# A change to a kernel

A Trainium2 kernel in raw Bass. Each change is traced through the code before it is run; then its result is given, and at the end why.

## The inputs

From the reference program:

~~~python
kernel_name = 'mk_seq_preln_d2_jaxref_r4_0e266a'
~~~

The reference program's inputs, by name, type and shape:

~~~text
L0_attn_x: float32 [1, 4096, 256]
L0_attn_Wk: float32 [64, 256]
L0_attn_Wv: float32 [64, 256]
L0_attn_Wq: float32 [64, 256]
L0_attn_fast_alpha: float32 []
L0_attn_slow_alpha: float32 []
L0_attn_nm_w1: float32 [128, 64]
L0_attn_nm_b1: float32 [128]
L0_attn_nm_w2: float32 [64, 128]
L0_attn_nm_b2: float32 [64]
L0_attn_ir_w1: float32 [64, 256]
L0_attn_ir_b1: float32 [64]
L0_attn_ir_w2: float32 [1, 64]
L0_attn_ir_b2: float32 [1]
L0_attn_pw: float32 [3, 256]
L0_attn_Wo: float32 [256, 64]
L0_attn_norm_w: float32 [64]
L0_ffn_w_router: float32 [256, 8]
L0_ffn_w1: float32 [8, 256, 1024]
L0_ffn_b1: float32 [8, 1024]
L0_ffn_w2: float32 [8, 1024, 256]
L0_ffn_b2: float32 [8, 256]
L1_attn_time_decay: float32 [256]
L1_attn_time_first: float32 [256]
L1_attn_W_tm: float32 [256, 768]
L1_attn_g1: float32 [256]
L1_attn_b1: float32 [256]
L1_attn_tmk: float32 [1, 1, 256]
L1_attn_tmv: float32 [1, 1, 256]
L1_attn_tmr: float32 [1, 1, 256]
L1_attn_W_cm: float32 [256, 1024]
L1_attn_W_cp: float32 [1024, 256]
L1_attn_g2: float32 [256]
L1_attn_b2: float32 [256]
L1_attn_cmk: float32 [1, 1, 256]
L1_attn_cmr: float32 [1, 1, 256]
L1_ffn_w1_w: float32 [1024, 256]
L1_ffn_w1_s: float32 [1024]
L1_ffn_w2_w: float32 [1024, 256]
L1_ffn_w2_s: float32 [1024]
L1_ffn_h1_w: float32 [1024, 1024]
L1_ffn_h1_s: float32 [1024]
L1_ffn_h2_w: float32 [1024, 1024]
L1_ffn_h2_s: float32 [1024]
L1_ffn_w3_w: float32 [256, 1024]
L1_ffn_w3_s: float32 [256]
~~~

## The kernel

This version passes the check below. Parts that the changes do not touch are left out, as marked.

~~~python
import math
import concourse.bass as bass
from concourse import mybir
from contextlib import ExitStack
S, D, DS, HID, NE = 4096, 256, 64, 1024, 8
CH = 128
NC = S // CH
KT = D // 128
BT = 512
NB = S // BT
CPB = BT // CH
PJ = 3 * DS + 3
# ... lines 13 to 51 left out
def build(nc, A):
    fp32, f32r, i32, u32 = mybir.dt.float32, mybir.dt.float32r, mybir.dt.int32, mybir.dt.uint32
    ALU, ACT, AX = mybir.AluOpType, mybir.ActivationFunctionType, mybir.AxisListType
    ds = bass.ds
    ctx = ExitStack()
    with ctx:
# ... lines 58 to 65 left out
            return ctx.enter_context(nc.psum_tensor(name, [128, 512], fp32))
        shapes = (("w1", D, HID), ("w2", D, HID), ("h1", HID, HID), ("h2", HID, HID), ("w3", HID, D))
        WORDS = sum(r * c for _, r, c in shapes)
        raw_d = nc.dram_tensor("ffn_copy", (WORDS,), fp32, kind="Internal").ap()
        raw, o = {}, 0
        for n, rows, cols in shapes:
            raw[n] = raw_d[o:o + rows * cols].rearrange("(r c) -> r c", c=cols)
            o += rows * cols
        hw_d = nc.dram_tensor("hidden_weight_blocks", (2 * NP7, 128, 4 * 512), fp32, kind="Internal").ap()
        hw_rows = hw_d.rearrange("i p (k n) -> i p k n", n=512)
        hsrc, o = {}, 2 * D * HID
        for n in ("h1", "h2"):
            hsrc[n] = A["ffn"][o:o + HID * HID].rearrange("(r c) -> r c", c=HID)
            o += HID * HID
        def quarter(layer, out_half, in_half):
            h = hsrc[("h1", "h2")[layer]]
            return h[in_half * 512:(in_half + 1) * 512, out_half * 512:(out_half + 1) * 512].rearrange("(k p) n -> p k n", p=128)
        x_tok_d = A["x"].rearrange("o (c p) d -> p (o c) d", p=CH)
        z1_d = nc.dram_tensor("z1_by_expert", (NE * S, ZW), fp32, kind="Internal").ap()
        x2_d = nc.dram_tensor("tokens_behind_spare_rows", (TT + S, D), fp32, kind="Internal").ap()
        x2_blocks = x2_d[TT:TT + S, :].rearrange("(b c p) d -> b p c d", c=CPB, p=CH)
        def sb(name, shape, dt=fp32, to=None):
            return (to or ctx).enter_context(nc.sbuf_tensor(name, shape, dt))
        def f32(ap):
            return ap.bitcast(fp32)
        ident = sb("ident", [128, 128])
        one_m = sb("one_m", [128, 128])
        slotz = sb("slotz", [128, NC, 2], i32)
        tiles0 = sb("tiles0", [1, NE + 1], i32)
        own0 = sb("own0", [1, NE], i32)
        small = sb("small", [128, 16, NC])
        sc8 = sb("sc8", [128, 8])
        NV = 15
        (W_, U_, TMK, TMV, TMR, G1, B1, G2, B2, CMK, CMR, QMK, QMV, QMR, QCK) = range(NV)
        QCR = NV
        vec = sb("vec", [128, NV + 1, KT])
# ... lines 102 to 108 stand in the diff
        Z1 = sb("Z1", [128, NC, ZW], to=pz)
        st1 = sb("st1", [128, KT, HID], to=pz)
        st2 = sb("st2", [128, HID // 128, D], to=pz)
        OH = sb("OH", [128, NC, 2, NE], to=pz)
        SF = sb("SF", [128, NC, 2], to=pz)
        LG = sb("LG", [128, NC, NE], to=pz)
        cnt8 = sb("cnt8", [128, 4, NE], to=pz)
        spare = sb("spare_rows", [128, 2], to=pz)
        iota8 = sb("iota8", [128, CPB, NE], to=pz)
        pa = ctx.enter_context(ExitStack())
        PR = sb("PR", [128, NC, 200], to=pa)
        NU = sb("NU", [DS, S], to=pa)
        wcat = sb("wcat", [128, KT, PJ], to=pa)
        wvi = sb("wvi", [128, KT, 2 * DS], to=pa)
        sw = sb("small_weights", [128, SWC], to=pa)
        sw_ = {n: sw[r0:r1, c0:c1] for n, r0, r1, c0, c1 in SW}
        nm1T, nm2T, ir2T, woT, normw = sw_["nm1T"], sw_["nm2T"], sw[:, IR2:IR2 + 1], sw_["woT"], sw_["normw"]
        b_ir1, b_nm1, b_nm2 = sw[:, BIR:BIR + 1], sw_["b_nm1"], sw_["b_nm2"]
        wroT = sw_["wroT"].rearrange("p (k n) -> p k n", k=KT)
        woN = sb("woN", [2 * DS, D], to=pa)
        scal = sb("scal", [128, 3], to=pa)
        st = sb("st", [128, NC, 6], to=pa)
        mv = sb("mv", [128, NC, 2], to=pa)
        zT = sb("zT", [128, 2, KT, BT], to=pa)
        vgT = sb("vgT", [128, BT], to=pa)
        hT = sb("hT", [128, BT], to=pa)
        maskL = sb("maskL", [128, 2, 2, 128], to=pa)
        maskQ = sb("maskQ", [128, 2, 128], to=pa)
        pw_s = sb("pw_s", [128, 2, 132], to=pa)
        lam = sb("lam", [128, 2], to=pa)
        rev = sb("rev", [128, 2], to=pa)
        beta = sb("beta", [128, 2], to=pa)
        blam = sb("blam", [128, 2], to=pa)
        alC = sb("alC", [128, 2], to=pa)
        state = sb("state", [128, 2, DS], to=pa)
        st2f = st2[:, :, :].rearrange("p k d -> p (k d)")
# ... lines 145 to 147 left out
        X = st2f[:, 1024:2048].rearrange("p (a b c d n) -> p a b c d n", a=2, b=2, c=2, d=2)
# ... lines 149 to 161 left out
        big = sb("big", [128, NC, DS], to=pa)
# ... lines 163 to 171 left out
        iota_i = mask[:, :, :].bitcast(i32)
        thr_i = sb("thr_i", [128, S // TT], i32, to=pa)
        tok_i = sb("tok_i", [128, NC + 2], i32, to=pa)
# ... lines 175 to 178 left out
        ckb = sb("ckb", [128, 2, CK], i32, to=pa)
        zero = sb("zero", [128, 4 * ZW], to=pa)
        ge = sb("ge", [128, CPB * NE + 3 * CPB], to=pa)
        B = [bank(f"bank{i}") for i in range(8)]
        XL = 4
        XP = (0, CPB, 2 * CPB, 4 * CPB, NC)
# ... lines 185 to 215 left out
        ck_ld, ck_st = [sem(f"check_loaded_{q}") for q in range(2)], sem1("check_taken")
        assert WORDS == NC * 128 * CK
# ... lines 218 to 234 left out
        def _(sp):
# ... lines 236 to 266 left out
            sp.wait_ge(pp_ps, NC)
# ... lines 268 to 273 left out
        EARLY = (NB - 4) * CPB
        first_bank = (4, 1)
        TURNS = NC // 2
        LAST = NB - 1
        bank_in_turns = dict(gate=5, back=5, o=7, out=(5, 7), z=(7, 7), logits=5, ranks=7)
        bank_behind = dict(gate=0, back=1, o=2, out=(3, 4), z=(0, 1), logits=2, ranks=3)
        def bank_of(b, item):
            return (7, 6) if (b, item) == (LAST - 1, "z") else (bank_behind if b == LAST else bank_in_turns)[item]
        def block_of(u, parity, lag):
            b = (u - lag) // 2
            return b if u % 2 == parity and u >= lag and b < NB else None
        def scatter(pool, b, lo, hi):
            pool.wait_ge(sl_rdy, b + 1)
            for i in range(lo, hi):
                c, n = b * CPB + i // 2, i % 2
                pool.indirect_dma_start(z1_d, bass.IndirectOffsetOnAxis(slotz[:, c, n:n + 1].bitcast(u32), 0),
                                        Z1[:, c, :], None).then_inc(scat, 16)
        @block.gpsimd
        def _(pool):
            go = Steps(pool, p_st)
            go(nc.gpsimd.memset(ident[:, :], 0.0))
            nc.gpsimd.memset(one_m[:, :], 1.0)
            go(nc.gpsimd.memset(tri[:, :], 1.0))
            go(nc.gpsimd.affine_select(out=ident[:, :], in_=ident[:, :], compare_op=ALU.not_equal, fill=1.0,
                                       base=0, pattern=[[-1, 128]], channel_multiplier=1))
            go(nc.gpsimd.affine_select(out=tri[:, :], in_=tri[:, :], compare_op=ALU.is_gt, fill=0.0,
                                       base=0, pattern=[[1, 128]], channel_multiplier=-1))
            nc.gpsimd.iota(thr_i[:, :], pattern=[[TT, S // TT]], base=0, channel_multiplier=0)
            nc.gpsimd.iota(tok_i[:, 0:NC], pattern=[[CH, NC]], base=TT, channel_multiplier=1)
            nc.gpsimd.iota(tok_i[:, NC:NC + 2], pattern=[[128, 2]], base=0, channel_multiplier=1)
            go(nc.gpsimd.iota(iota_i[:, :, :], pattern=[[0, CPB], [1, NE]], base=0, channel_multiplier=0))
            nc.gpsimd.tensor_copy(thr[:, :], thr_i[:, :])
            nc.gpsimd.tensor_copy(Z1[:, :, TOK], tok_i[:, 0:NC])
            nc.gpsimd.tensor_copy(spare[:, :], tok_i[:, NC:NC + 2])
            go(nc.gpsimd.tensor_copy(iota8[:, :, :], iota_i[:, :, :]))
            nc.gpsimd.memset(sc8[:, :], 0.0).then_inc(consts, 1)
# ... lines 310 to 316 stand in the diff
                load_words(q, q)
            def turn(t):
                for j in range(2):
                    c = t * 2 + j
                    pool.wait_ge(kqt_rdy, c + 1)
                    if t >= 2:
                        pool.wait_ge(pp_ps, c - 3)
                    nc.gpsimd.tensor_tensor(KQT[:, t % 2, j, 3, :], KQT[:, t % 2, j, 2, :], lamr[:, :],
                                            ALU.mult).then_inc(lq_rdy, 1)
                    if c + 2 < NC:
                        load_words(c + 2, j)
            def hidden_sums(n):
                if n == 0:
                    pool.wait_ge(hw_cp, 16 * 2 * NP7)
                else:
                    pool.wait_ge(hw_add, 16 * 4 * n)
                to, more = ((W_S3, None), (W_S1, None), (W_S2, W_S1), (W_S4, W_S2))[n]
                for layer in range(2):
                    source = quarter(layer, 1, 0) if more is None else hw_rows[layer * NP7 + more]
                    for k in (0, 2):
                        pool.dma_start(hw_rows[layer * NP7 + to][:, k:k + 2, :], source[:, k:k + 2, :],
                                       accum_op=ALU.add).then_inc(hw_add, 16)
            turn(0)
            for u in range(2 * NB + 5):
                if u + 1 < TURNS:
                    turn(u + 1)
                if 0 <= u - (TURNS - 4) < 4:
                    hidden_sums(u - (TURNS - 4))
                b = block_of(u, 1, 7)
                if b == 0:
                    pool.wait_ge(bulk, BULK)
                if b is not None:
                    scatter(pool, b, 0, CPB)
                b = block_of(u, 0, 8)
                if b is not None and b < NB - 1:
                    scatter(pool, b, CPB, 2 * CPB)
            scatter(pool, LAST, 0, 2)
        @block.vector
        def _(dve):
            V = nc.vector
            go = steps.on(dve)
            def blk(b):
                return slice(b * CPB, (b + 1) * CPB)
            def ln_stats(cs):
                for c in range(cs.start, cs.stop):
                    if c in XP:
                        dve.wait_ge(ld_x[XP.index(c)], 16)
                    last = V.bn_stats(st[:, c, :], x_tok[:, c, :])
                go(last)
                for c in range(cs.start, cs.stop):
                    last = V.bn_aggr(mv[:, c, :], st[:, c, :])
                go(last)
            def variances_of(cs):
                V.tensor_scalar(small[:, T0, cs], mv[:, cs, 1], 1e-5, None, ALU.add).then_inc(sq_rdy, 1)
            def deviations(cs, group):
                dve.wait_ge(sq_done, group)
                go(V.reciprocal(small[:, RSTD, cs], small[:, T0, cs]))
            def z_rows(b):
                for c in range(b * CPB, (b + 1) * CPB):
# ... lines 376 to 382 stand in the diff
                al = scal[:, m:m + 1]
                go(V.tensor_scalar(beta[:, m:m + 1], al, -1.0, 1.0, ALU.mult, ALU.add))
                V.memset(pw_s[:, m, 0:1], 0.0)
                go(V.tensor_tensor_scan(pw_s[:, m, 1:129], al.broadcast_to([128, 128]), ident[:, :], 0.0,
                                        ALU.mult, ALU.add))
                V.tensor_copy(maskQ[:, m, :], pw_s[:, m, 0:128])
                V.tensor_copy(rev[:, m:m + 1], pw_s[:, m, 128:129])
                V.tensor_scalar(maskL[:, m, 1, :], pw_s[:, m, 0:128], beta[:, m:m + 1], None,
                                ALU.mult).then_inc(mk_rdy, 1)
            groups = [slice(0, CPB), slice(CPB, 2 * CPB), slice(2 * CPB, 4 * CPB), slice(4 * CPB, NC)]
            ln_stats(groups[0])
            variances_of(groups[0])
            deviations(groups[0], 1)
            z_rows(0)
            ln_stats(groups[1])
            variances_of(groups[1])
            dve.wait_ge(mk_ps, 1)
            for m in range(2):
                V.tensor_copy(maskL[:, m, 0, :], B[4][:, m * 128:(m + 1) * 128])
                V.tensor_copy(lamr[half[m], :], B[6][half[m], 128 * (m + 1):128 * (m + 2)]).then_inc(mk_cp, 1)
                go(V.tensor_copy(lam[:, m:m + 1], B[6][:, m:m + 1]))
                V.tensor_scalar(alC[:, m:m + 1], B[6][:, 2 + m:3 + m], scal[:, m:m + 1], None, ALU.mult).then_inc(mk_out, 1)
                go(V.tensor_tensor(blam[:, m:m + 1], beta[:, m:m + 1], lam[:, m:m + 1], ALU.mult))
            deviations(groups[1], 2)
            z_rows(1)
            ln_stats(groups[2])
            variances_of(groups[2])
            def importance(b):
                dve.wait_ge(pj_ps, 2 * b + 3)
                V.tensor_scalar(small[:, US, blk(b)], B[3 if b < NB - 1 else 5][:, 400:400 + CPB], scal[:, 2:3], 0.0, ALU.add,
                                ALU.is_gt).then_inc(us_out, 1)
            def projected(b, h):
                dve.wait_ge(pj_ps, 2 * b + (h + 1))
                V.tensor_copy(PR[:, b * CPB + 2 * h:b * CPB + 2 * h + 2, 0:PJ],
                              B[(3, 5)[h]][:, 0:400].rearrange("p (j n) -> p j n", j=2)[:, :, 0:PJ]).then_inc(pj_out, 1)
            def neuron_rows(b):
                dve.wait_ge(nu_ps, b + 1)
                V.tensor_scalar(NU[:, b * BT:(b + 1) * BT], B[7][0:DS, :], b_nm2[:, :], None, ALU.add).then_inc(nu_out, 1)
            def key_sums(b):
                dve.wait_ge(kq2_rdy, b + 1)
                V.tensor_reduce(small[:, RK, blk(b)], big[:, 0:CPB, :], AX.X, ALU.add)
                V.tensor_reduce(small[:, RQ, blk(b)], big[:, CPB:2 * CPB, :], AX.X, ALU.add).then_inc(kq2_out, 1)
                dve.wait_ge(pj_out, 2 * b + 2)
                go(V.tensor_tensor(big[:, 2 * CPB:3 * CPB, :], PR[:, blk(b), pj(0)], PR[:, blk(b), pj(2 * DS)], ALU.mult))
                go(V.tensor_reduce(small[:, QKD, blk(b)], big[:, 2 * CPB:3 * CPB, :], AX.X, ALU.add))
# ... lines 428 to 441 left out
            def token_weights():
                key_norms(slice(EARLY, NC), 6)
# ... lines 444 to 502 left out
            def apply(t, p, n):
                for j in range(2):
                    inv = inverse(p, j)
                    x_ = X[:, p, j, :, :, :].rearrange("p a m d -> p (a m d)")
# ... lines 507 to 515 left out
                        V.tensor_copy(x_, B[2 + j][:, 0:256]).then_inc(ap_rdy, 1)
                    else:
                        V.tensor_tensor(x_[half[1]], x_[half[1]], B[2 + j][half[1], 0:256], ALU.subtract).then_inc(ap_rdy, 1)
            def rows_w(t, p, j):
                c = t * 2 + j
                dve.wait_ge(w_ps, c + 1)
                V.tensor_tensor(Wb[:, j, :].rearrange("p (m n) -> p m n", m=2), X[:, p, j, 0, :, :],
                                B[6][:, 256:384].rearrange("p (m n) -> p m n", m=2), ALU.subtract).then_inc(w_rdy, 1)
            def next_state(t, j):
                c = t * 2 + j
                dve.wait_ge(pp_ps, c + 1)
                for m in range(2):
                    last = V.scalar_tensor_tensor(state[half[m], m, :], state[half[m], m, :], alC[half[m], m:m + 1],
                                                  B[6][half[m], 384 + m * DS:384 + (m + 1) * DS], ALU.mult, ALU.add)
                last.then_inc(f_rdy, 1)
            def partial_outputs(t, j):
                c = t * 2 + j
                k_, v_ = PR[:, c, pj(0)], PR[:, c, pj(DS)]
                by = lambda s_: small[:, s_, c:c + 1]
                from_fast, from_slow = B[6][:, 0:DS], B[6][:, DS:2 * DS]
                V.tensor_scalar(k_, from_fast, by(T0), None, ALU.mult).then_inc(po_st, 1)
                V.scalar_tensor_tensor(v_, from_fast, -0.5, v_, ALU.mult, ALU.add).then_inc(po_st, 1)
                dve.wait_ge(po_st, c * 5 + 1)
                V.scalar_tensor_tensor(k_, from_slow, by(T2), k_, ALU.mult, ALU.add).then_inc(po_st, 1)
                dve.wait_ge(po_st, c * 5 + 2)
                V.scalar_tensor_tensor(v_, from_slow, -0.5, v_, ALU.mult, ALU.add).then_inc(pp_rdy, 1)
            def rest_of_outputs(t, j):
                c = t * 2 + j
                k_ = PR[:, c, pj(0)]
                by = lambda s_: small[:, s_, c:c + 1]
                dve.wait_ge(po_st, c * 5 + 3)
                V.scalar_tensor_tensor(k_, Wb[:, j, 0:DS], by(T1), k_, ALU.mult, ALU.add).then_inc(po_st, 1)
                dve.wait_ge(po_st, c * 5 + 4)
                V.scalar_tensor_tensor(k_, Wb[:, j, DS:2 * DS], by(T3), k_, ALU.mult, ALU.add).then_inc(po_st, 1)
                dve.wait_ge(f_rdy, c + 2)
            def new_state(t, j):
# ... lines 552 to 562 stand in the diff
                V.tensor_scalar(small[:, NG_, blk(b)], small[:, UN, blk(b)], 1.0 / (1.0 + 1e-6), LOGIT, ALU.mult,
                                ALU.is_gt).then_inc(ng_rdy, 1)
            def neuron_steps(b):
                dve.wait_ge(gc_rdy, b + 1)
                go(V.scalar_tensor_tensor(bN, B[bank_of(b, "gate")][0:DS, :], 0.1, NU[:, b * BT:(b + 1) * BT], ALU.mult, ALU.mult))
            def neurons(b):
                q = b % 2
                first = 0.0 if b == 0 else nsT[0:DS, 1 - q, BT - 1:BT]
                V.tensor_tensor_scan(nsT[0:DS, q, :], aN, bN, first, ALU.mult, ALU.add).then_inc(ns_rdy, 1)
                dve.wait_ge(ns_rdy, b + 1)
            def outputs(b):
                dve.wait_ge(po_st, 5 * CPB * (b + 1))
                dve.wait_ge(nst_ps, b + 1)
                if b >= 1:
                    dve.wait_ge(ot_ps, b)
                for j in range(CPB):
                    c = b * CPB + j
                    last = V.scalar_tensor_tensor(ot[:, j, :], B[bank_of(b, "back")][:, j * CH:j * CH + DS], small[:, P2, c:c + 1],
                                                  PR[:, c, pj(0)], ALU.mult, ALU.add)
                last.then_inc(o_rdy, 1)
            def mean_squares(b):
                dve.wait_ge(os_rdy, b + 1)
                go(V.tensor_reduce(small[:, RO, blk(b)], ts, AX.X, ALU.add))
                V.tensor_scalar(small[:, RO, blk(b)], small[:, RO, blk(b)], 1.0 / DS, 1e-6, ALU.mult,
                                ALU.add).then_inc(ro_rdy, 1)
            def out_scale(b):
                dve.wait_ge(ro_d, b + 1)
                go(V.reciprocal(small[:, RO, blk(b)], small[:, RO, blk(b)]))
            def residual(b, h):
                dve.wait_ge(wo_ps, 2 * b + h + 1)
                for n in range(2):
                    c = b * CPB + 2 * n + h
                    last = V.scalar_tensor_tensor(x_tok[:, c, :], B[bank_of(b, "out")[h]][:, n * D:(n + 1) * D],
                                                  small[:, RO, c:c + 1], x_tok[:, c, :], ALU.mult, ALU.add)
                last.then_inc(x1_rdy, 1)
            def stats(b):
# ... lines 599 to 618 left out
            def choose(b, n):
                src, m_ = ((LG[:, blk(b), :], M1), (lg2[:, :, :], M2))[n]
                which = (Z1[:, blk(b), WHO], small[:, UN, blk(b)])[n]
                go(V.tensor_reduce(small[:, m_, blk(b)], src, AX.X, ALU.max))
                if n == 1:
                    V.tensor_tensor(ge[:, GS], small[:, M2, blk(b)], small[:, M1, blk(b)], ALU.subtract).then_inc(ge_rdy, 1)
                go(V.tensor_tensor(pick[:, :, :], src, bc(small[:, m_, blk(b)]), ALU.is_equal))
                go(V.scalar_tensor_tensor(pick[:, :, :], pick[:, :, :], -64.0, iota8[:, :, :], ALU.mult, ALU.add))
                go(V.tensor_reduce(which, pick[:, :, :], AX.X, ALU.min))
                go(V.tensor_tensor(OH[:, blk(b), n, :], pick[:, :, :], bc(which), ALU.is_equal))
                if n == 0:
                    V.tensor_tensor(three(ge[:, GA]), src, bc(small[:, M1, blk(b)]), ALU.subtract)
                    go(V.scalar_tensor_tensor(lg2[:, :, :], OH[:, blk(b), 0, :], -3e38, LG[:, blk(b), :], ALU.mult, ALU.add))
                else:
                    go(V.tensor_tensor(mask[:, :, :], OH[:, blk(b), 0, :], OH[:, blk(b), 1, :], ALU.add))
                    for c in range(CPB - 1):
                        go(V.tensor_tensor(seen[:, b % 2, c + 1, :], seen[:, b % 2, c, :], mask[:, c, :], ALU.add))
                    V.tensor_tensor(seen[:, (b + 1) % 2, 0, :], seen[:, b % 2, CPB - 1, :], mask[:, CPB - 1, :],
                                    ALU.add).then_inc(rk_rdy, 1)
                    dve.wait_ge(rk_rdy, b + 1)
            GA, GS, GD, GF = slice(0, CPB * NE), *(slice(CPB * (NE + n), CPB * (NE + n + 1)) for n in range(3))
            def gates(b):
                dve.wait_ge(ge_d, b + 1)
                go(V.tensor_reduce(ge[:, GD], three(ge[:, GA]), AX.X, ALU.add))
                go(V.reciprocal(ge[:, GF], ge[:, GD]))
                go(V.tensor_tensor(Z1[:, blk(b), GL], ge[:, GF], ge[:, GS], ALU.mult))
                go(V.tensor_tensor(Z1[:, blk(b), DG], ge[:, GF], Z1[:, blk(b), GL], ALU.subtract))
            def take_ranks(b):
                dve.wait_ge(rk_ps, b + 1)
                rank = B[bank_of(b, "ranks")][:, 64:64 + CPB * NE].rearrange("p (c o e) -> p c o e", o=1, e=NE).broadcast_to([128, CPB, 2, NE])
                V.tensor_tensor(rkoh[:, :, :, :], OH[:, blk(b), :, :], rank, ALU.mult).then_inc(rk_tk, 1)
            def places(b):
                dve.wait_ge(rk_tk, b + 1)
                go(V.tensor_reduce(SF[:, blk(b), :], rkoh[:, :, :, :], AX.X, ALU.add))
                V.tensor_copy(slotz[:, blk(b), :], SF[:, blk(b), :]).then_inc(sl_rdy, 1)
            def at(u, parity, lag, stage, *args):
                b = block_of(u, parity, lag)
                if b is not None:
                    stage(b, *args)
            def turn(u):
# ... lines 659 to 665 stand in the diff
                at(u, 1, 7, take_ranks)
                if u == 0:
                    key_sums(LAST - 1)
                    neuron_rows(LAST)
                if deltas:
                    apply(t, p, 1)
                if u == 0:
                    importance(LAST)
                    key_sums(LAST)
                    dve.sem_inc(sq_rdy, 1)
                if tail:
                    rows_w(t - 1, 1 - p, 0)
                at(u, 0, 4, out_scale)
                at(u, 0, 6, choose, 1)
                at(u, 1, 3, neuron_steps)
                at(u, 1, 5, norm)
                if deltas:
                    apply(t, p, 2)
                if u == 0:
                    share_differences()
                if tail:
                    next_state(t - 1, 0)
                    partial_outputs(t - 1, 0)
                if deltas:
                    apply(t, p, 3)
                if head:
                    masks(t + 1, 1 - p, 0)
                if tail:
                    rest_of_outputs(t - 1, 0)
                at(u, 0, 4, residual, 0)
                at(u, 1, 3, neurons)
                at(u, 1, 7, places)
                if deltas:
                    apply(t, p, 4)
                if tail:
                    rows_w(t - 1, 1 - p, 1)
                at(u, 0, 4, residual, 1)
                at(u, 1, 3, outputs)
                if deltas:
                    apply(t, p, 5)
                if tail:
                    next_state(t - 1, 1)
                    partial_outputs(t - 1, 1)
                    if not head:
                        rest_of_outputs(t - 1, 1)
                if deltas:
                    apply(t, p, 6)
                if head:
                    masks(t + 1, 1 - p, 1)
                if u == 0:
                    token_weights()
                if deltas:
                    apply(t, p, 7)
                if tail and head:
# ... lines 720 to 726 stand in the diff
                at(u, 1, 3, mean_squares)
            go(V.tensor_scalar(seen[:, 0, 0, :], iota8[:, 0, :], float(S // 128), None, ALU.mult))
            for j in range(2):
                masks(0, 0, j, first_bank[j])
            for u in range(TURNS):
                turn(u)
            t, b5, b6, b7 = TURNS - 1, LAST - 2, LAST - 1, LAST
            take_logits(b5)
            choose(b5, 0)
            rows_w(t, t % 2, 0)
            out_scale(b6)
            new_state(t, 0)
            rows_w(t, t % 2, 1)
            choose(b5, 1)
            new_state(t, 1)
            neuron_gates(b7)
            residual(b6, 0)
            residual(b6, 1)
            neuron_steps(b7)
            neurons(b7)
            stats(b6)
            outputs(b7)
            take_ranks(b5)
            variances(b6)
            mean_squares(b7)
            norm(b6)
            gates(b5)
            places(b5)
            out_scale(b7)
            residual(b7, 0)
            residual(b7, 1)
            stats(b7)
            variances(b7)
            norm(b7)
            take_logits(b6)
# ... lines 762 to 777 left out
            go(V.tensor_reduce(cnt8[:, 3, :], over[:, :, :], AX.X, ALU.add))
# ... lines 779 to 784 left out
        def _(act):
# ... lines 786 to 826 left out
                A_.activation(KQ[:, p, j, 0, :], PR[:, c, pj(0)], ACT.Copy, scale=by(RK))
                A_.activation(KQ[:, p, j, 2:4, :], PR[:, c, pj(2 * DS)].rearrange("p (o d) -> p o d", o=1).broadcast_to([128, 2, DS]),
                              ACT.Copy, scale=by(RQ))
                A_.activation(KQ[:, p, j, 1, :], PR[:, c, pj(0)], ACT.Copy, scale=by(RKU)).then_inc(kq_rdy, 1)
            def right_side(t, p, j):
                c = t * 2 + j
                if t >= 2:
                    act.wait_ge(pp_ps, c - 3)
                act.wait_ge(kq_rdy, c + 1)
                for m in range(2):
                    A_.activation(KR[:, p, j, m, :], KQ[:, p, j, m, :], ACT.Copy, scale=rev[:, m:m + 1])
                    A_.activation(X[:, p, j, 1, m, :], KQ[:, p, j, m, :], ACT.Copy, scale=blam[:, m:m + 1])
                A_.activation(X[:, p, j, 0, 0, :], PR[:, c, pj(DS)], ACT.Copy, scale=beta[:, 0:1])
                A_.activation(X[:, p, j, 0, 1, :], PR[:, c, pj(DS)], ACT.Copy, scale=small[:, UB, c:c + 1]).then_inc(x_rdy, 1)
            def transposed(t, p, j, bk=4):
                c = t * 2 + j
                act.wait_ge(kqt_ps, c + 1)
                if t >= 2:
                    act.wait_ge(lq_rdy, c - 3)
                kqt = B[bk][:, 0:384].rearrange("p (a n) -> p a n", a=3)
                A_.activation(KQT[:, p, j, 0:3:2, :], kqt[:, 0:3:2, :], ACT.Copy)
                A_.activation(GR[half[0], j, 0:3:2, :], kqt[half[0], 0:3:2, :], ACT.Copy)
                A_.activation(GR[half[1], j, 1, :], kqt[half[1], 0, :], ACT.Copy).then_inc(kqt_rdy, 1)
            def square(t, p, n):
                for j in range(2):
                    act.wait_ge(sq_ps, t * (2 * SQUARES + 2) + (2 * n + j + 1))
                    if n == 1:
                        act.wait_ge(ap_rdy, t * (2 * LEVELS) + (j + 1))
                    src = B[j][:, 0:256].rearrange("p (m f n) -> p m f n", m=2, f=2)
                    to = pair(p, j, (n + 1) % 2)
                    if n < SQUARES - 1:
                        A_.activation(to, src, ACT.Copy).then_inc(sq_cp, 1)
                    else:
                        A_.activation(to[:, :, 0, :], src[:, :, 0, :], ACT.Copy).then_inc(sq_cp, 1)
            def corner_products(t, p):
                for j in range(2):
# ... lines 863 to 868 stand in the diff
                              ACT.Copy).then_inc(yt_rdy, 1)
            def v_squares(b):
                act.wait_ge(pp_rdy, b * CPB + (CPB + 1))
                A_.activation(vsq, PR[:, blk(b), pj(DS)], ACT.Square).then_inc(vq_rdy, 1)
            def decays(b):
                act.wait_ge(gc_ps, b + 1)
                if b >= 1:
                    act.wait_ge(ns_rdy, b)
                A_.activation(aN, B[bank_of(b, "gate")][0:DS, :], ACT.Copy, bias=1.0, scale=-0.1).then_inc(gc_rdy, 1)
            def o_squares(b):
                act.wait_ge(o_rdy, b + 1)
                A_.activation(ts, ot, ACT.Square).then_inc(os_rdy, 1)
            def out_root(b):
                act.wait_ge(ro_rdy, b + 1)
                A_.activation(small[:, RO, blk(b)], small[:, RO, blk(b)], ACT.Sqrt).then_inc(ro_d, 1)
            def out_columns(b):
                act.wait_ge(ot_ps, b + 1)
                if b >= 1:
                    act.wait_ge(wo_ps, 2 * b)
                A_.activation(oT2, B[bank_of(b, "o")][:, 0:256].rearrange("p (q n) -> p q n", q=2), ACT.Copy).then_inc(oT_rdy, 1)
            def gate_exponentials(b):
                act.wait_ge(ge_rdy, b + 1)
                n = CPB * (NE + 1)
                A_.activation(ge[:, 0:n], ge[:, 0:n], ACT.Exp).then_inc(ge_d, 1)
            def norm_root(b):
                act.wait_ge(ve_rdy, b + 1)
                A_.activation(small[:, VE, blk(b)], small[:, VE, blk(b)], ACT.Sqrt).then_inc(ve_d, 1)
            def rows(b, h):
                act.wait_ge(nm_rdy, b + 1)
                for c in range(b * CPB + 2 * h, b * CPB + 2 * h + 2):
                    last = A_.activation(Z1[:, c, 0:D], x_tok[:, c, :], ACT.Identity, bias=small[:, NM, c:c + 1],
                                         scale=small[:, RST1, c:c + 1])
                last.then_inc(z1_rdy, 1)
            def columns(b, k):
                act.wait_ge(z1_ps, 2 * b + k + 1)
                if b >= 1 and k == 0:
# ... lines 905 to 910 left out
            def turn(u):
                t, p, deltas, head, tail = u, u % 2, u < TURNS, u + 1 < TURNS, 1 <= u <= TURNS
                if deltas:
                    square(t, p, 0)
                if u == 0:
                    key_squares(LAST - 1)
                if tail:
                    yt(t - 1)
                at(u, 0, 4, out_root)
                at(u, 1, 5, norm_root)
                if deltas:
                    square(t, p, 1)
                if u == 0:
                    key_squares(LAST)
                if head:
                    transposed(t + 1, 1 - p, 0)
                at(u, 1, 3, decays)
                at(u, 0, 4, out_columns)
                if deltas:
                    square(t, p, 2)
                    right_side(t, p, 0)
                at(u, 1, 5, rows, 0)
                if u == 0:
                    key_roots(6, slice(EARLY, NC))
                if deltas:
                    square(t, p, 3)
                    right_side(t, p, 1)
                at(u, 1, 5, rows, 1)
                at(u, 0, 6, gate_exponentials)
                if u == 0:
                    act.wait_ge(sq_rdy, 7)
                    A_.activation(small[:, P0:P0 + 3, :], small[:, P0:P0 + 3, :], ACT.Exp).then_inc(sq_done, 1)
                if deltas:
                    square(t, p, 4)
                if head:
                    transposed(t + 1, 1 - p, 1)
                at(u, 1, 5, columns, 0)
# ... lines 948 to 954 stand in the diff
                if t + 2 < TURNS:
                    prepare(t + 2, p, 1)
            roots(1, slice(0, CPB))
            roots(2, slice(CPB, 2 * CPB))
            z_columns(0)
            act.wait_ge(ld_v, 16)
            for i in range(NB):
                if i == 2:
                    roots(4, slice(4 * CPB, NC))
                if i == EARLY // CPB + 1:
                    key_roots(5, slice(0, EARLY))
                if 1 <= i < NB - 1:
                    z_columns(i + 1)
                v_columns(i)
                if i == 0:
                    z_columns(1)
                    roots(3, slice(2 * CPB, 4 * CPB))
                if i == NB - 1:
                    for j in range(2):
                        transposed(0, 0, j, first_bank[j])
                importance_hidden(i)
                if 1 <= i < NB - 1:
                    key_squares(i - 1)
                neuron_hidden(i)
                if i == NB - 2:
                    for j in range(2):
                        prepare(0, 0, j)
            for j in range(2):
                prepare(1, 1, j)
            for u in range(TURNS):
                turn(u)
            b6, b7 = LAST - 1, LAST
            yt(TURNS - 1)
            out_root(b6)
            out_columns(b6)
# ... lines 990 to 1009 left out
        def _(pe):
# ... lines 1011 to 1083 left out
            def level(t, p, n):
                for j in range(2):
# ... lines 1086 to 1108 left out
                    elif n < LEVELS - 1:
# ... lines 1110 to 1114 left out
                        for m in range(2):
                            for h in half:
                                last = T.matmul(out[h, :, m, :], inv[h, m, :], X[h, p, j, :, m, :], start=True, stop=True)
                    else:
                        for m in range(2):
                            last = T.matmul(out[half[1], :, m, :], corner_inverse(p, j)[half[0], m, :], X[half[0], p, j, :, m, :],
                                            start=True, stop=True)
                    last.then_inc(ap_ps, 1)
            def y_transposes(t, p):
                pe.wait_ge(ap_rdy, (t + 1) * (2 * LEVELS))
                pe.wait_ge(pp_rdy, t * 2 + 1)
                for j in range(2):
                    last = T.transpose(B[6][:, j * 128:(j + 1) * 128], X[:, p, j, 1, :, :].rearrange("p m d -> p (m d)"), I_)
# ... lines 1128 to 1190 left out
            def z1_columns(b, k):
                pe.wait_ge(z1_rdy, 2 * b + 2)
                if k == 1 and b == LAST - 1:
                    pe.wait_ge(pp_rdy, NC + 1)
# ... lines 1195 to 1299 left out
        to_row, to_row_last = sb("row_of_token", [128, 2], i32, to=pb), sb("last_row_of_token", [128, 2], i32, to=pb)
# ... lines 1301 to 1351 left out
        def _(sp):
# ... lines 1353 to 1364 left out
            sp.wait_ge(scat, 16 * 2 * NC)
# ... lines 1366 to 1602 left out
        st3 = sb("st3", [128, NC, 6], to=pc)
        mv3 = sb("mv3", [128, NC, 2], to=pc)
# ... lines 1605 to 2154 left out
        flw, flg, flr = sb("flw", [128, 2], i32, to=pe_), sb("flg", [128, 2], to=pe_), sb("flr", [1, 2], i32, to=pe_)
# ... lines 2156 to 2167 left out
        low_out = sb("low_halves", [128, 1024], mybir.dt.bfloat16, to=pd)
# ... lines 2169 to 2277 left out
        def _(dve):
# ... lines 2279 to 2317 left out
                for k in range(KT):
                    last = V.tensor_tensor(rr[:, b % 3, k, :], B[6 + k][:, :], rr[:, b % 3, k, :], ALU.mult)
                last.then_inc(ev_d, 1)
            def residual(b):
                q = b % 2
                dve.wait_ge(ev_d, b + 1)
                dve.wait_ge(csx_ld[q], 16 * (b // 2 + 1))
                V.tensor_tensor(IN[:, q, 2, :, :], rr[:, b % 3, :, :], IN[:, q, 2, :, :], ALU.add).then_inc(x3_rdy, 1)
            for b in range(NB):
                if b >= 1:
                    low(b - 1, PAIRS - 1)
                if b == 0:
                    dve.wait_ge(kx_rdy, 1)
                keys(b, 0)
                if b >= 1:
                    centre(b + 1)
                square_keys(b, 0)
                receptance(b)
                if b == 0:
                    scale(1)
                if b >= 2:
                    residual(b - 2)
                for i in range(1, PAIRS):
                    keys(b, i)
                    if b == 0 and i == 2:
                        low_x(1)
                    if b >= 1 and i == PAIRS - 1 and b + 1 < NB:
                        low_x(b + 1)
                    if b >= 1 and i == PAIRS - 2:
                        scale(b + 1)
                    square_keys(b, i)
                    if b >= 1 and i == PAIRS - 1:
                        values(b - 1)
                    low(b, i - 1)
            low(NB - 1, PAIRS - 1)
            centre(NB + 1)
# ... lines 2354 to 2362 stand in the diff
            dve.wait_ge(low_bits, 2)
            V.tensor_scalar(flr[0:1, 0:1], B[0][0:1, 0:1], 0.0, None, ALU.is_gt).then_inc(low_bits, 1)
            scale(NB + 1)
            values(NB - 1)
            residual(NB - 1)
        @block.scalar
        def _(act):
            A_ = nc.scalar
            def parts(b):
                act.wait_ge(cin_ld[b % 2], loaded(b))
                if b >= 3:
                    act.wait_ge(x3_rdy, b - 2)
                if b >= 1:
                    for k in range(KT):
                        A_.activation(kx[b % 2][:, k, :], IN[:, b % 2, 1, k, :], ACT.Copy, scale=vec[:, QCK, k:k + 1])
                for k in range(KT):
                    last = A_.activation(rr[:, b % 3, k, :], IN[:, b % 2, 1, k, :], ACT.Copy, scale=vec[:, QCR, k:k + 1])
                last.then_inc(pv_rdy, 1)
            def squares(b):
                act.wait_ge(xc_rdy, b + 1)
                A_.activation(sq, IN[:, b % 2, 0, :, :], ACT.Square).then_inc(sqr_rdy, 1)
            def deviation(b):
                if 1 < b <= NB:
                    nc.scalar.preload_act_table_set(LOG_EXP)
                act.wait_ge(var_ps, b + 1)
                A_.activation(rs[:, :], B[1][:, :], ACT.Ln, bias=epsv[:, 1:2]).then_inc(lnv, 1)
                act.wait_ge(lnv, b + 1)
                A_.activation(rs[:, :], rs[:, :], ACT.Exp, scale=-0.5).then_inc(rs_rdy, 1)
            def normed(b):
                act.wait_ge(xs_rdy, b + 1)
                if b >= 1:
                    act.wait_ge(rr_rdy, b)
                for k in range(KT):
                    last = A_.activation(XN[:, k, :], IN[:, b % 2, 0, k, :], ACT.Identity, bias=vec[:, B2, k:k + 1],
                                         scale=vec[:, G2, k:k + 1])
                last.then_inc(xn_f, 1)
# ... lines 2399 to 2408 left out
            def low_halves(j, n):
# ... lines 2410 to 2413 left out
                half = words.bitcast(mybir.dt.uint16).rearrange("p (n t) -> p n t", t=2)[:, :, 0]
                A_.activation(low_out[:, :], half, ACT.Copy, accum_out=lows[:, 2 * j + n, :]).then_inc(lows_rdy, 1)
# ... lines 2416 to 2448 left out
        def _(pe):
# ... lines 2450 to 2480 left out
            for b in range(NB + 1):
                for i in range(PAIRS):
# ... lines 2483 to 2492 left out
                    if i == 2 and b == NB:
                        pe.wait_ge(low_bits, 1)
                        nc.tensor.matmul(B[0][:, 0:1], one_m[:, :], flg[:, 0:1], start=True, stop=True).then_inc(low_bits, 1)
# ... lines 2496 to 2550 left out
        class Layer:
            def __init__(self, n, into, spare):
# ... lines 2553 to 2559 left out
                X = 4 * (n % 2)
                self.X, self.Y = X, 4 - X
# ... lines 2562 to 2646 left out
        def _(dve):
# ... lines 2648 to 2691 left out
            def sums(lay, what, m):
                step = (1, 3, 4, 5, 6)[what]
                bank = B[(lay.X if step % 2 == 0 else lay.Y) + m][:, :]
# ... lines 2695 to 2796 left out
        def _(act):
# ... lines 2798 to 2841 left out
            def first_copy(lay, m):
# ... lines 2843 to 2845 left out
                A_.activation(U2[:, m, :], B[lay.X + m][:, :], ACT.Copy).then_inc(p1_rdy, 1)
            def gelu(lay, what, m):
# ... lines 2848 to 2850 left out
                if what == G_11:
                    act.wait_ge(prod, read(lay.use + 2) - 3 + m)
                    act.wait_ge(t_rdy, summed_tokens(lay.n, T_1, 1))
                    src = B[lay.X + m][:, :]
# ... lines 2855 to 2934 left out
        def _(pe):
# ... lines 2936 to 2944 left out
            def blocks(exact):
# ... lines 2946 to 2961 left out
                def hidden(lay):
# ... lines 2963 to 2994 left out
                    for step in range(7):
# ... lines 2996 to 3002 left out
                        for m in range(4):
                            free(step, m)
                            bank = B[(lay.X if step % 2 == 0 else lay.Y) + m][:, :]
# ... lines 3006 to 3097 left out
~~~

## The check

Each version is built for the chip and then run in the instruction-level simulator with its race detector on. The run must end, and the outputs must be finite and agree with the reference within bounds. A version can fail by a data race, a semaphore race, a deadlock, NaN or inf, wrong values, a read of memory that it has not written, or a refusal by the build. The simulator fills memory that was never written with NaN and refuses most reads of bytes that still belong to an earlier tile.

## Change 1, to the kernel above

~~~diff
--- before.py
+++ after.py
@@ -102,7 +102,8 @@
         epsv = sb("epsv", [128, 2])
         avg = sb("avg", [128, 128])
         CK = WORDS // (128 * NC)
-        lowb = sb("lowb", [128, CK], i32)
+        lowb = sb("lowb", [128, CK], mybir.dt.bfloat16)
+        word_sums = sb("sums_of_low_words", [128, NC, 1])
         px = ctx.enter_context(ExitStack())
         x_tok = sb("x_tok", [128, NC, D], to=px)
         pz = ctx.enter_context(ExitStack())
@@ -310,7 +311,8 @@
             nc.gpsimd.memset(zero[:, :], 0.0).then_inc(consts, 1)
             words = A["ffn"].rearrange("(c p n) -> c p n", p=128, n=CK).bitcast(i32)
             def load_words(c, q):
-                pool.wait_ge(ck_st, c + 1)
+                if c >= 2:
+                    pool.wait_ge(ck_st, c - 1)
                 pool.dma_start(ckb[:, q, :], words[ds(c, 1)].rearrange("o p n -> (o p) n")).then_inc(ck_ld[q], 16)
             pool.wait_ge(mk_cp, 2)
             for q in range(2):
@@ -376,7 +378,6 @@
                     last = V.tensor_scalar(Z1[:, c, 0:D], x_tok[:, c, :], mv[:, c, 0:1], small[:, RSTD, c:c + 1],
                                            ALU.subtract, ALU.mult)
                 last.then_inc(z_rdy, 1)
-            V.memset(lowb[:, :], 0).then_inc(ck_st, 2)
             dve.wait_ge(ld_s, 16)
             dve.wait_ge(consts, 2)
             for m in range(2):
@@ -552,11 +553,6 @@
                 next_state(t, j)
                 partial_outputs(t, j)
                 rest_of_outputs(t, j)
-            def fold_words(t, j):
-                c = t * 2 + j
-                dve.wait_ge(ck_ld[j], t * 16 + 16)
-                dve.wait_ge(ck_st, c + 2)
-                V.tensor_tensor(lowb[:, :], lowb[:, :], ckb[:, j, :], ALU.bitwise_or).then_inc(ck_st, 1)
             def neuron_gates(b):
                 dve.wait_ge(vq_rdy, b + 1)
                 go(V.tensor_reduce(small[:, UN, blk(b)], vsq, AX.X, ALU.add))
@@ -659,7 +655,6 @@
                 t, p, deltas, head, tail = u, u % 2, u < TURNS, u + 1 < TURNS, 1 <= u <= TURNS
                 if deltas:
                     apply(t, p, 0)
-                    fold_words(t, 0)
                 at(u, 0, 6, take_logits)
                 at(u, 0, 6, choose, 0)
                 at(u, 1, 7, gates)
@@ -720,7 +715,6 @@
                     rest_of_outputs(t - 1, 1)
                 if deltas:
                     dve.wait_ge(ap_rdy, (t + 1) * (2 * LEVELS))
-                    fold_words(t, 1)
                 at(u, 0, 2, neuron_gates)
                 at(u, 0, 4, stats)
                 at(u, 0, 4, variances)
@@ -863,6 +857,13 @@
                     act.wait_ge(sq_ps, t * (2 * SQUARES + 2) + (2 * SQUARES + j + 1))
                     A_.activation(corner_inverse(p, j)[half[0]], B[j][half[0], 0:128].rearrange("p (m n) -> p m n", m=2),
                                   ACT.Copy).then_inc(sq_cp, 1)
+            def sum_words(t, j):
+                c = t * 2 + j
+                act.wait_ge(ck_ld[j], t * 16 + 16)
+                if c >= 1:
+                    act.wait_ge(ck_st, c)
+                low_half = ckb[:, j, :].bitcast(mybir.dt.uint16).rearrange("p (n t) -> p n t", t=2)[:, :, 0]
+                A_.activation(lowb[:, :], low_half, ACT.Copy, accum_out=word_sums[:, c, :]).then_inc(ck_st, 1)
             def yt(t):
                 act.wait_ge(yt_ps, t + 1)
                 A_.activation(YT[:, :, :], B[6][:, 0:256].rearrange("p (j n) -> p j n", j=2),
@@ -948,7 +949,9 @@
                 if t + 2 < TURNS:
                     prepare(t + 2, p, 0)
                 if deltas:
+                    sum_words(t, 0)
                     corner_products(t, p)
+                    sum_words(t, 1)
                 at(u, 1, 3, o_squares)
                 at(u, 1, 5, columns, 1)
                 at(u, 0, 2, v_squares)
@@ -2354,9 +2357,7 @@
             residual(NB - 2)
             dve.wait_ge(f_hi, 1)
             V.tensor_tensor(fT[1][:, :, :], IN[:, 0, 0, :, :], f32(fT[0][:, :, :]), ALU.subtract).then_inc(f_rdy2, 1)
-            go(V.tensor_scalar(lowb[:, :], lowb[:, :], 0xFFFF, None, ALU.bitwise_and))
-            go(V.tensor_reduce(flw[:, 0:1], lowb[:, :], AX.X, ALU.max))
-            go(V.tensor_copy(flg[:, 0:1], flw[:, 0:1]))
+            go(V.tensor_reduce(flg[:, 0:1], word_sums[:, :, 0], AX.X, ALU.add))
             dve.wait_ge(lows_rdy, 2 * NB)
             go(V.tensor_reduce(flg[:, 1:2], lows[:, :, 0], AX.X, ALU.add))
             V.tensor_tensor(flg[:, 0:1], flg[:, 0:1], flg[:, 1:2], ALU.add).then_inc(low_bits, 1)
~~~

### Trace

**1. The diff by hunk.**
- Setup: `lowb` goes from i32 to bf16 [128, CK]; `word_sums` [128, NC, 1] fp32 is new.
- Pool: `load_words(c, q)` waits `ck_st >= c - 1` for c >= 2 and not at all for c = 0, 1. Before, it waited `c + 1`.
- Vector: the memset of `lowb` with `ck_st` +2 goes, as do `fold_words` and its two calls.
- Scalar: `sum_words` is new. It reads `ckb[:, j, :]`, writes `lowb` and `word_sums[:, c, :]`, and adds 1 to `ck_st`. It is called on both sides of `corner_products`.
- Last vector part: the AND, max and copy through `lowb`/`flw` become one add-reduce of `word_sums` into `flg[:, 0:1]`.

**2. Sizes.** WORDS = 3 × 262144 + 2 × 1048576 = 2883584, so CK = 2883584 / 4096 = 704. `lowb` shrinks from 2816 to 1408 bytes per partition and `word_sums` takes 128, so space falls by 1280. Both new sizes are multiples of 32, so the tensors behind keep their alignment.

**3. The operands of the new activation.** `ckb[:, j, :]` is [128, 704] i32. Bitcast to uint16 it is 1408 wide; split as (n t) with t = 2 and index 0 it is [128, 704] at a step of two elements. That matches `lowb`'s 704. Offsets are multiples of 2 bytes. The passing code has the same form in `low_halves`: a uint16 half, a bf16 output, ACT.Copy and `accum_out=lows[...]`. The Trainium skill's ScalarE table page says the accumulator output adds the fp32 results along the free dimension and works with bf16 operands. The destination is a [128, 1] fp32 slice.

Does `accum_out` need `word_sums` filled first? No printed line fills `word_sums`, and the lines that might fill `lows` are left out. The ScalarE pages describe a sum held in the engine's accumulator, not a read of the destination. Slots c = 0..31 are each written once, so nothing visible reads unwritten bytes. This remains a small doubt.

**4. Semaphore counts of `ck_st`.** Loads 0 and 1 start without a wait, into fresh halves of `ckb`. Pool `turn(0)`, j = 0 calls `load_words(2, 0)`, which waits 1: met by `sum_words(0, 0)`, the reader of `ckb[:, 0]`. Load 3 waits 2, met by `sum_words(0, 1)`. Middle trip t = 7: load 16 waits 15, the increment of chunk 14 in the same half. Last: load 31 waits 30, the increment of chunk 29, same half. All increments come from one engine, and `act.wait_ge(ck_st, c)` makes each follow the one before. That wait also orders the write-after-write on `lowb`. The end value is 32, and no printed wait still expects the old total of 34.

**5. Counts of `ck_ld`.** Load c = 2t + j adds 16 to `ck_ld[j]`, and the reader waits `t * 16 + 16`. Load c + 2 is issued only after chunk c has been consumed, so each semaphore has one DMA in flight. The DMA page's shared-semaphore hazard does not arise.

**6. Can the later increment deadlock?** `fold_words(t, 0)` ran near the start of the vector turn; `sum_words(t, 0)` runs near the end of ACT's turn. In pool `turn(t)` the load for j = 0 stands before the j = 1 product that raises `lq_rdy` to 2t + 2. That increment now needs ACT's turn t to be almost over.

Does ACT need it earlier? `transposed(t + 1, ·, j)` waits `lq_rdy >= c - 3` with c = 2t + 2 + j. For j = 1 that is 2t, the product of chunk 2t - 1, which stands behind `sum_words(t - 1, 0)`, in ACT's previous turn. At t = 1: `lq_rdy >= 2` needs load 2 issued, hence `ck_st >= 1` from ACT's turn 0. It is met.

**7. The same question for PE.** PE's waits on `lq_rdy` are left out. Slot 3 of KQT is freed by `pool.wait_ge(pp_ps, c - 3)`, so its reader finishes by `pp_ps` of its chunk. The vector engine consumes that in `partial_outputs(t - 1, ...)` under `tail`, one turn later. By then ACT's turn t - 1 is over. Nothing printed makes `sq_ps` or `kqt_ps` of turn t depend on the late `lq_rdy`.

Pool `turn(t + 1)` already waited, through load 2t + 3, for `fold_words(t, 1)` at the end of the vector turn. Now it waits for `sum_words(t, 1)` at the end of ACT's turn, a similar place.

**8. Do the loads reach ACT in time?** `sum_words(t, 0)` needs load 2t, issued in pool `turn(t - 1)` during loop trip t - 2. The pool's earlier obligations there include scatters of trips up to t - 3 and `pp_ps >= 2t - 5`, which is two turns old. At t = 15, chunks 30 and 31 are issued in pool `turn(14)` at trip 13, behind `hidden_sums(0)`, which waits `hw_cp`. The same load already lay behind that copy for the vector engine. ACT does not feed the copy in any printed line.

**9. Waits that left with the vector code.** Removed are `ck_ld[j]` and `ck_st` waits on the vector engine. Does another vector access rely on them? Pool outputs read by vector code (`iota8`, `thr`, `ident`) are covered by `dve.wait_ge(consts, 2)` or go through other engines. Pool's scatter of Z1 waits `sl_rdy`. The pool read of `lamr` is ordered by `mk_cp`, kept before the first load. The vector turn's wait on `ap_rdy` stays in place.

**10. The final read.** `word_sums` is written by ACT in the first block and read by the vector engine in a later block. No wait on `ck_st >= 32` is printed. Is it ordered? The queues of ScalarE are strict FIFO, and many ACT operations with waited-on increments follow `sum_words(15, 1)`: `o_squares`, `yt(15)`, `out_root`. `yt(15)` raises `yt_rdy`, and the remaining outputs, the scatters and `sp.wait_ge(scat, 16 * 2 * NC)` come behind that work, with block ends between. The old last fold (`ck_st` = 34) had no waiter either.

**11. The value.** `flg` was the largest low half; it is now the sum of non-negative low halves. It is zero exactly when all are zero. Its upper bound over everything is 65535 × 2883584, about 1.9e11, finite in fp32. The only printed use is the ones matmul followed by `ALU.is_gt` 0. The index t = 0 picks the low half, as in `low_halves`. `go` orders the reduce before the later add.

**12. Weighing.** No fault is found in the printed lines. The riskiest new access is the refill of `ckb` under ACT's read, closed by `pool.wait_ge(ck_st, c - 1)`; next comes the cross-block read of `word_sums`. The residual risk is a left-out wait on `lq_rdy` or `ck_st`. The forecast is a pass.

Verdict before the run: it passes the check (chance of passing: 83 in 100).

### Result

The version passed the check.

## Why change 1 passed

A near version was refused by the build:

~~~text
AssertionError: ran out of SBUF while allocating tensor ge (dt.float32[128, 44]); need 176B, have 96B (base=229248, top=229344)
  line 3096, in kernel: build(nc, A)
  line 182, in build: ge = sb("ge", [128, CPB * NE + 3 * CPB], to=pa)
  line 88, in sb: return (to or ctx).enter_context(nc.sbuf_tensor(name, shape, dt))
~~~

From that version to this one:

~~~diff
--- before.py
+++ after.py
@@ -103,5 +103,5 @@
         avg = sb("avg", [128, 128])
         CK = WORDS // (128 * NC)
-        lowb = sb("lowb", [128, CK])
+        lowb = sb("lowb", [128, CK], mybir.dt.bfloat16)
         word_sums = sb("sums_of_low_words", [128, NC, 1])
         px = ctx.enter_context(ExitStack())
~~~

The tightest place is SBUF space. `word_sums` adds NC × 4 = 128 bytes per partition in front of a nearly full pool. The line that pays for it is `lowb = sb("lowb", [128, CK], mybir.dt.bfloat16)`: CK = 704, so `lowb` takes 1408 bytes instead of 2816, and the two tensors together need 1280 fewer than the old `lowb` alone.

The near version differs only there: `lowb = sb("lowb", [128, CK])` defaults to fp32, 2816 bytes, so its growth is the full 128. Its message says `ge` needs 176B and has 96B. Taking off the 128, the kernel before the change had 224 at `ge` and 48 left after it, so 128 more could not fit and fell 80 short. With bf16, `ge` meets 1504 bytes. The rule comes from the builder's message; the sizes come from the code.

The narrow type costs no accuracy. `lowb` is now only the activation's unread elementwise output, and the total goes to fp32 `word_sums` through `accum_out`. The Trainium skill's ScalarE table page says the accumulator adds the fp32 results.

The refill of `ckb` is kept right by `pool.wait_ge(ck_st, c - 1)`: load c starts after chunk c - 2 in the same half was summed.

On a chip. No chip run of this version is shown, and a pass in the simulator leaves that open.

The trace in hindsight. The forecast was right. Step 2 decided the space question: 2816 down to 1408 + 128, a fall of 1280. It did not show how little room there was, 48 bytes by the near version's message, and step 12 named the `ckb` refill as riskiest instead. One detail of step 11 is false: the old `flg` was not the largest low half. `fold_words` ORed each chunk's words into `lowb`, so after the AND with 0xFFFF the max took the largest of the ORed low halves. Both that value and the new sum are zero exactly when all low halves are zero, so the conclusion of step 11 stands.

Recounted and correct: load 31 waits 30, a last `ck_st` of 32 against the old 34, and `lq_rdy >= 2` at t = 1, behind load 2 and `ck_st >= 1`.

Steps 7 and 10 rested partly on left-out lines: PE's use of `lq_rdy`, and the order between ACT's last sum and the vector read of `word_sums`. The pass settles these for the checker, as well as step 3's doubt about an unfilled `accum_out` destination.

To carry over. When a change adds a tensor to nearly full SBUF and turns an old buffer into a discarded elementwise output, add the bytes per partition with each tensor's actual dtype, including the helper's default. Check also that the value that matters leaves through the fp32 accumulator, so that the narrow output loses nothing.
